# A change to a kernel

A Trainium2 kernel in raw Bass. Each change is traced through the code before it is run; then its result is given, and at the end why.

## The inputs

From the reference program:

~~~python
kernel_name = 'mk_recurrent_d2_jaxref_r4_5af280'
~~~

The reference program's inputs, by name, type and shape:

~~~text
L0_attn_x: float32 [2, 2048, 256]
L0_attn_W_Q: float32 [256, 256]
L0_attn_W_K: float32 [256, 256]
L0_attn_W_V: float32 [256, 256]
L0_attn_W_o: float32 [256, 256]
L0_ffn_centroids: float32 [8, 256]
L0_ffn_ln_g: float32 [8, 256]
L0_ffn_ln_b: float32 [8, 256]
L0_ffn_w1: float32 [8, 1024, 256]
L0_ffn_b1: float32 [8, 1024]
L0_ffn_w2: float32 [8, 256, 1024]
L0_ffn_b2: float32 [8, 256]
L1_attn_Wqkv: float32 [256, 768]
L1_attn_bqkv: float32 [768]
L1_attn_Wproj: float32 [256, 256]
L1_attn_bproj: float32 [256]
L1_ffn_norm_weight: float32 [256]
L1_ffn_gate_weight: bfloat16 [8, 256]
L1_ffn_gate_bias: bfloat16 [8]
L1_ffn_mlp1_weight: bfloat16 [8, 512, 256]
L1_ffn_mlp1_bias: bfloat16 [8, 512]
L1_ffn_mlp2_weight: bfloat16 [8, 256, 256]
L1_ffn_mlp2_bias: bfloat16 [8, 256]
~~~

## The kernel

This version passes the check below. Parts that the changes do not touch are left out, as marked.

~~~python
from contextlib import ExitStack
import numpy as np
import concourse.bass as bass
from concourse import mybir
F32 = mybir.dt.float32
BF16 = mybir.dt.bfloat16
I32 = mybir.dt.int32
U32 = mybir.dt.uint32
ALU = mybir.AluOpType
ACT = mybir.ActivationFunctionType
AX = mybir.AxisListType
P = 128
D = 256
KD = D // P
H = 16
DH = D // H
HG = 4
NG = H // HG
GW = HG * DH
S = 2048
# ... lines 21 to 27 stand in the diff
EPS = 1e-5
SLOT0 = 40
SLOT1 = 72
CH = 512
CT = CH // P
NC = S // CH
# ... lines 34 to 37 left out
C_ID, C_UP, C_MQ, C_MK, C_ONE, C_K128, C_SLOT, C_PICK = 0, 128, 256, 384, 512, 640, 704, 784
# ... lines 39 to 56 left out
class Core:
    def __init__(self, nc, stack):
        self.nc, self.stack, self.held = nc, stack, []
    def sb(self, name, shape, dt=F32, stack=None):
        return (stack or self.stack).enter_context(self.nc.sbuf_tensor(name, shape, dt))
    def ps(self, name, cols, dt=F32, stack=None):
        return (stack or self.stack).enter_context(self.nc.psum_tensor(name, [P, cols], dt))
    def sem(self, name):
        return self.stack.enter_context(self.nc.semaphore(name))
    def phase_sem(self, name):
        self.held.append(self.nc.alloc_semaphore(name))
        return self.held[-1]
    def end_phase(self):
        self.nc.clear_and_free_semaphores(self.held)
        self.held = []
        self.nc.all_engine_barrier()
    def dram(self, name, shape, dt=F32):
        return self.nc.dram_tensor(name, shape, dt).ap()
def bc(ap, axis, n):
    ap = ap.unsqueeze(axis)
    shape = list(ap.shape)
    shape[axis] = n
    return ap.to_broadcast(shape)
def load_constants(core, T):
    nc = core.nc
    T.cst = core.sb("cst", [P, C_COLS])
    T.idb = core.sb("idb", [P, P], BF16)
    T.mqb = core.sb("mqb", [P, P], BF16)
    T.mkb = core.sb("mkb", [P, P], BF16)
    T.zero = core.sb("zero", [P, D])
    T.idf = T.cst[:, C_ID:C_ID + P]
# ... lines 88 to 91 left out
        def _(sp):
            sp.dma_start(T.cst[:, :], T.cst_dram).then_inc(cst_in, 16)
        @block.gpsimd
        def _(pool):
            pool.memset(T.zero[:, :], 0.0).then_inc(zero_done, 1)
        @block.vector
        def _(dve):
            dve.wait_ge(cst_in, 16)
            dve.tensor_copy(T.idb[:, :], T.idf)
            dve.tensor_copy(T.mqb[:, :], T.cst[:, C_MQ:C_MQ + P])
            dve.tensor_copy(T.mkb[:, :], T.cst[:, C_MK:C_MK + P])
# ... lines 103 to 112 left out
def norm_project(core, T, L, x_dram, w_dram, X):
    nc = core.nc
    W3 = 3 * D
    NQ = 4
    TQ = NT // NQ
    NPAIR = NT // 2
    with ExitStack() as st:
        sb = lambda n, s, d=F32: core.sb(f"a{L}_{n}", s, d, st)
        ps = lambda n, c, d=F32: core.ps(f"a{L}_{n}", c, d, st)
        sem = lambda n: core.phase_sem(f"a{L}_{n}")
        w = sb("w", [P, KD, W3])
        cent = sb("cent", [P, KD, NE])
        bs = [sb(f"bs{k}", [P, NT, 6]) for k in range(2)]
# ... lines 126 to 133 left out
        psT = [ps(f"psT{u}", 512) for u in range(2)]
        psQ = [ps(f"psQ{u}", 1024) for u in range(2)]
        x_in = [sem(f"x_in{q}") for q in range(NQ)]
        w_in = sem("w_in")
        stat = sem("stat")
# ... lines 139 to 143 left out
        xn_kept = sem("xn_kept")
# ... lines 145 to 151 left out
        passed = sem("passed")
        X2 = X[:, :, :].rearrange("p t d -> p (t d)")
        aff2 = T.aff[:, :, :].rearrange("p t e -> p (t e)")
        xd = x_dram.rearrange("(t p) d -> p t d", p=P)
        if L:
            bias = sb("bias", [P, W3])
# ... lines 158 to 165 left out
            biased = sem("biased")
# ... lines 167 to 172 left out
            squared = sem("squared")
        def pairs(eng, lo, hi, body):
# ... lines 175 to 195 stand in the diff
                for q in range(NQ):
                    sp.dma_start(X[:, TQ * q:TQ * q + TQ, :], xd[:, TQ * q:TQ * q + TQ, :])\
                        .then_inc(x_in[q], 16)
                    if q == 0:
                        sp.dma_start(w[:, :, :], w_dram.rearrange("(k p) n -> p k n", p=P)).then_inc(w_in, 16)
                        if L == 0:
                            sp.dma_start(cent[:, :, :],
                                         T.cent_dram.rearrange("(k p) n -> p k n", p=P)).then_inc(w_in, 16)
                        else:
# ... lines 205 to 216 stand in the diff
                    sp.sem_inc(outq[0], 16)
                    sp.sem_inc(outq[1], 16)
                for q in range(NQ):
                    b = q * NB // NQ
# ... lines 221 to 227 stand in the diff
                                sp.wait_ge(left_act, n + 3)
                                sp.wait_ge(left_dve, n + 3)
                                sp.dma_start(dst, src).then_inc(out[u], 16)
                            else:
                                sp.wait_ge(biased, n + 3)
# ... lines 233 to 251 left out
            def _(dve):
# ... lines 253 to 258 left out
                    calls[0] += 1
                def invert(k, q):
# ... lines 261 to 292 stand in the diff
                        dve.tensor_scalar(xs[u][:, :], x_t, mu, rs, ALU.subtract, ALU.mult)\
                            .then_inc(xn_ready, 1)
                        dve.tensor_scalar(x_t, x_t, mu, rs, ALU.subtract, ALU.mult).then_inc(xn_kept, 1)
                        if L == 0:
                            dve.wait_ge(xn_ready, n + 1)
                            dve.sem_inc(passed, 1)
                            dve.bn_stats(bs[1][:, :, :].rearrange("p t s -> p (t s)")[:, bass.ds(n * 6, 6)],
                                         xs[u][:, :])
                def leave(p, v, q):
                    for u in range(2):
# ... lines 303 to 322 left out
                        sn = bc(bc(tab(sinT), 1, 2 * HG), 1, NG)
                        dve.tensor_tensor(m[:, 0], qk[:, :, :, :, 0], cs, ALU.mult)
                        dve.tensor_tensor(m[:, 1], qk[:, :, :, :, 1], sn, ALU.mult).then_inc(dve_mul, 1)
# ... lines 326 to 338 stand in the diff
                        with pool.Fori(0, TS // 2) as i:
                            for u in range(2):
                                n = b * TS + 2 * i + u
                                pool.wait_ge(biased, n + 3)
                                pool.wait_ge(outq[u], 16 * (b * TS // 2 + i) + 16)
# ... lines 344 to 358 left out
            def _(act):
                act.sem_inc(xT_ready, 2)
                act.sem_inc(squared if L else left_act, 2)
                def root(k, q):
# ... lines 363 to 375 stand in the diff
                        act.wait_ge(projected, n + 1)
                        act.copy(xT[2 * v + u][:, :], psT[u][:, 0:D]).then_inc(xT_ready, 1)
                def leave(p, v, q):
                    for u in range(2):
                        n = 2 * p + u
                        if L == 0:
                            act.wait_ge(projected, n + 5)
                            act.wait_ge(out[u], 16 * p + 16)
                            act.copy(qs[u][:, 0:512], psQ[u][:, 0:512]).then_inc(left_act, 1)
                        else:
                            act.wait_ge(xn_kept, n + 1)
                            act.activation(nf2[:, bass.ds(n * D, D)], X2[:, bass.ds(n * D, D)],
                                           ACT.Copy).then_inc(cast, 1)
                            act.wait_ge(cast, n + 1)
# ... lines 390 to 402 stand in the diff
                        pe.wait_ge(xT_ready, n + 1)
                        for k in range(KD):
                            t = pe.transpose(psT[u][:, k * P:k * P + P], xs[u][:, k * P:k * P + P], T.idf)
                        t.then_inc(transposed, 1)
                def project(p, v, q):
                    for u in range(2):
# ... lines 409 to 416 left out
                        for a, z in ((0, 512), (512, W3)):
                            for k in range(KD):
                                m = pe.matmul(psQ[u][:, a:z], lhs[:, k * P:k * P + P], w[:, k, a:z],
                                              start=(k == 0), stop=(k == KD - 1))
                        if L == 0:
                            for k in range(KD):
# ... lines 423 to 432 stand in the diff
    G = 4
    NGR = NT // G
    with ExitStack() as st:
        sb = lambda n, s, d=F32: core.sb(f"r_{n}", s, d, st)
        ps = lambda n, c, d=F32: core.ps(f"r_{n}", c, d, st)
        sem = lambda n: core.phase_sem(f"r_{n}")
# ... lines 439 to 446 left out
        psT = [ps(f"psT{u}", G * D, BF16) for u in range(2)]
# ... lines 448 to 456 left out
        left = sem("left")
        with nc.Block() as block:
            @block.sync
            def _(sp):
                sp.dma_start(nw[:, :], T.nw_dram.partition_broadcast(P)).then_inc(tab_in, 16)
                sp.dma_start(gw[:, :, :], T.gw_dram.rearrange("(k p) n -> p k n", p=P)).then_inc(tab_in, 16)
                sp.dma_start(gb[:, :], T.gb_dram.partition_broadcast(P)).then_inc(tab_in, 16)
# ... lines 464 to 483 left out
            def _(act):
                act.sem_inc(copied, 2)
                act.wait_ge(mean_ok, 1)
                act.activation(std[:, :], ms[:, :], ACT.Sqrt).then_inc(std_ok, 1)
                for g in range(NGR):
                    act.wait_ge(transposed, g + 1)
                    act.wait_ge(scored, g + 1)
                    act.copy(nT[g % 2][:, :], psT[g % 2][:, :]).then_inc(copied, 1)
# ... lines 492 to 515 left out
def route(core, T, L):
    nc = core.nc
    NCH = L + 1
    NV = NCH * NT
    NS = (SLOT1 if L else SLOT0) + 2
    with ExitStack() as st:
        sb = lambda n, s, d=F32: core.sb(f"t{L}_{n}", s, d, st)
        ps = lambda n, c, d=F32: core.ps(f"t{L}_{n}", c, d, st)
        sem = lambda n: core.phase_sem(f"t{L}_{n}")
# ... lines 525 to 531 left out
        over = sb("over", [P, NE, NV])
# ... lines 533 to 541 left out
        psS = ps("psS", 512)
        step = sem("step")
# ... lines 544 to 556 left out
                def then(ins):
                    done[0] += 1
                    ins.then_inc(step, 1)
                    dve.wait_ge(step, done[0])
# ... lines 561 to 612 left out
            def _(act):
                if L:
                    act.wait_ge(differ, 1)
                    act.activation(ex[:, 1, :], ex[:, 0, :], ACT.Exp).then_inc(expd, 1)
            @block.tensor
            def _(pe):
                pe.wait_ge(onehot, 1)
                flat = oh[:, :, :].rearrange("p t e -> p (t e)")
                pe.matmul(psR[:, 0:NV * NE], T.cst[:, C_UP:C_UP + P], flat, start=True, stop=True)
                pe.matmul(psS[:, 0:NV * NE], T.cst[:, C_ONE:C_ONE + P], flat, start=True, stop=True)\
                    .then_inc(ranked, 1)
            @block.gpsimd
            def _(pool):
                pool.wait_ge(placed, 1)
                pool.wait_ge(T.cleared[L], 16)
                for v in range(NV):
                    rows = T.nf[:, v % NT, :] if L else T.X[:, v, :]
                    pool.indirect_dma_start(
                        out=T.sorted_dram[L], out_offset=bass.IndirectOffsetOnAxis(ap=T.pos[:, v:v + 1], axis=0),
                        in_=rows, in_offset=None).then_inc(scattered, 16)
                pool.wait_ge(scattered, 16 * NV)
# ... lines 634 to 637 left out
        sb = lambda n, s, d=F32: core.sb(f"e0_{n}", s, d, st)
        ps = lambda n, c, d=F32: core.ps(f"e0_{n}", c, d, st)
        sem = lambda n: core.phase_sem(f"e0_{n}")
# ... lines 641 to 649 left out
        psT = ps("psT", 512)
# ... lines 651 to 654 left out
        x_in = [sem(f"x_in{u}") for u in range(2)]
# ... lines 656 to 667 left out
        xd = T.sorted_dram[0].rearrange("(s p) d -> s p d", p=P)
# ... lines 669 to 788 left out
def experts1(core, T):
    nc = core.nc
    with ExitStack() as st:
        sb = lambda n, s, d=F32: core.sb(f"e1_{n}", s, d, st)
        ps = lambda n, c, d=F32: core.ps(f"e1_{n}", c, d, st)
        sem = lambda n: core.phase_sem(f"e1_{n}")
        W = 2 * F1
        NPT = 3
        NP = SLOT1 // 2
        KF = F1 // P
        w1 = sb("w1", [P, NE, KD, W], BF16)
        w2 = sb("w2", [P, NE, KF, D], BF16)
# ... lines 801 to 803 left out
        warm = sb("warm", [P, 1])
# ... lines 805 to 821 left out
        x_in = [sem(f"x_in{u}") for u in range(2)]
# ... lines 823 to 829 left out
        step = sem("step")
# ... lines 831 to 837 left out
        xd = T.sorted_dram[1].rearrange("(n s p) d -> n p s d", p=P, s=2)
        yd = T.result_dram[1].rearrange("(n s p) d -> n p s d", p=P, s=2)
        pair_of = lambda ap, n: ap[n] if isinstance(n, int) else ap[bass.ds(n, 1)].rearrange("n p s d -> (n p) s d")
        def over_pairs(eng, lo, hi, body):
            with eng.Fori(0, (hi - lo) // 2) as q:
                for v in range(2):
                    body(2 * q + (lo + v), (lo + v) % 2)
        def uses(n, u):
            return 8 * (n - u)
        with nc.Block() as block:
# ... lines 848 to 857 left out
                def load(n, u):
                    sp.wait_ge(x_turned, n + 1)
                    sp.dma_start(xs[u][:, :, :], pair_of(xd, n)).then_inc(x_in[u], 16)
# ... lines 861 to 865 left out
            def _(pool):
                pool.memset(row[:, :], 0.0).then_inc(row_ok, 1)
                pool.wait_ge(row_ok, 1)
                pool.memset(row[0:1, :], 1.0).then_inc(row_ok, 1)
# ... lines 870 to 874 left out
                    def then(ins, k):
                        ins.then_inc(step, 1)
                        dve.wait_ge(step, 5 * n + k)
# ... lines 878 to 898 left out
                def copy_x(n, u):
                    act.wait_ge(x_turned, n + 3)
                    act.wait_ge(hidden, n + 1)
                    act.copy(xT[u][:, :, :, :].rearrange("p s k t -> p (s k t)"), psX[u][:, 0:2 * D])\
                        .then_inc(xT_ready, 1)
# ... lines 904 to 924 left out
                def body(n, u):
                    copy_x(n + 2, u)
                    sigmoid(n + 1)
                    copy_y(n - 1, 1 - u)
                    copy_a(n)
                    store_y(n - 1, 1 - u)
# ... lines 931 to 937 left out
            def _(pe):
# ... lines 939 to 974 left out
                def layer2(n, u):
# ... lines 976 to 978 left out
                    for s, e in enumerate(es):
                        dst = psY[u][:, s * D:s * D + D]
# ... lines 981 to 993 left out
                def body(n, u):
                    layer1(n + 1, 1 - u)
                    turn_x(n + 2, u)
                    layer2(n - 1, 1 - u)
                    turn_a(n, u)
                over_pairs(pe, 1, NP - 1, body)
                layer2(NP - 2, 0)
# ... lines 1001 to 1135 stand in the diff
                sp.dma_start(w[:, :, :], w_dram.rearrange("(k p) n -> p k n", p=P)).then_inc(w_in, 16)
                if L:
# ... lines 1138 to 1221 stand in the diff
def piece_tiles(c, i4, h, kc):
# ... lines 1223 to 1228 left out
RING = 3
# ... lines 1230 to 1242 left out
def attention_plan(kind):
# ... lines 1244 to 1251 left out
    scores = [("score", 0, c, j, h) for c in range(NC) for j in range(CT * (c + 1)) for h in range(HG)]
# ... lines 1253 to 1273 left out
        _, _, c, j, _ = scores[n]
# ... lines 1275 to 1303 left out
def attention(core, T, L, O):
    nc = core.nc
    first, head, body, tail = (Plan(k) for k in ("first", "head", "body", "tail"))
    with ExitStack() as st:
        sb = lambda n, s, d=F32: core.sb(f"s{L}_{n}", s, d, st)
        ps = lambda n, c, d=F32: core.ps(f"s{L}_{n}", c, d, st)
        sem = lambda n: core.phase_sem(f"s{L}_{n}")
# ... lines 1311 to 1314 left out
        va = [sb(f"va{u}", [P, TS, HG, 32]) for u in range(2)]
# ... lines 1316 to 1325 left out
        psS = [ps(f"psS{i}", CH) for i in range(RING)]
# ... lines 1327 to 1331 left out
        passed = sem("passed")
        split = sem("split")
        parts_ready = sem("parts_ready")
        staged = sem("staged")
# ... lines 1336 to 1367 left out
        def split_unit(eng, u, m, passed=None):
# ... lines 1369 to 1374 left out
            def then(ins):
                done[0] += 1
                ins.then_inc(split, 1)
                eng.wait_ge(split, 8 * m + done[0])
                if passed is not None:
                    eng.sem_inc(passed, 1)
# ... lines 1381 to 1394 left out
        with nc.Block() as block:
            @block.sync
            def _(sp):
                for m in range(2):
                    sp.wait_ge(staged, m + 1)
                    sp.dma_start(raw[m][:, :, :].rearrange("p t c -> p (t c)"), qd[m]).then_inc(loaded[m], 16)
                with sp.Fori(1, NU // 2) as i:
                    for u in range(2):
                        m = 2 * i + u
                        sp.wait_ge(staged, m + 1)
                        sp.dma_start(raw[u][:, :, :].rearrange("p t c -> p (t c)"),
                                     qd[bass.ds(m, 1)].rearrange("n p c -> (n p) c")).then_inc(loaded[u], 16)
# ... lines 1407 to 1551 left out
            def _(dve):
# ... lines 1553 to 1558 left out
                def emit(plan, n, u, bank0, before):
                    for step, bank in plan.steps:
# ... lines 1561 to 1580 left out
                        elif kind == "lift":
                            _, _, c, pair = step
# ... lines 1583 to 1590 left out
                        elif kind == "finish":
# ... lines 1592 to 1596 left out
                            dst = O2[:, bass.ds(m * (TS * GW) + c * CT * GW, CT * GW)]
# ... lines 1598 to 1602 left out
def build(nc, ins, out):
    with ExitStack() as stack:
        core = Core(nc, stack)
        class T:
            pass
        T.cst_dram, T.cos_dram, T.sin_dram = ins["cst"], ins["cos"], ins["sin"]
        T.cent_dram, T.w1_dram, T.w2_dram = ins["cent"], ins["w1"], ins["w2"]
        T.gb0_dram, T.b1_dram, T.b2_dram = ins["gb0"], ins["b1"], ins["b2"]
        T.bqkv_dram, T.bproj_dram = ins["bqkv"], ins["bproj"]
        T.nw_dram, T.gw_dram, T.gb_dram = ins["nw"], ins["gw"], ins["gb"]
# ... lines 1613 to 1619 stand in the diff
        load_constants(core, T)
        T.w1_in = core.sem("w1_in")
        T.w2_in = core.sem("w2_in")
        T.cleared = [core.sem("cleared0"), core.sem("cleared1")]
        T.aff = core.sb("aff", [P, NT, NE])
# ... lines 1625 to 1637 stand in the diff
            with ExitStack() as sx:
                T.X = core.sb("X0", [P, NT, D], F32, sx)
# ... lines 1640 to 1648 stand in the diff
            T.X = core.sb("X1", [P, NT, D], F32, st)
            T.nf = core.sb("nf", [P, NT, D], BF16, st)
            T.ss = core.sb("ss", [P, NT], F32, st)
            norm_project(core, T, 1, x1_dram, ins["wqkv1"], T.X)
# ... lines 1653 to 1661 stand in the diff
    import numpy as _np
# ... lines 1663 to 1668 left out
        return _np.ascontiguousarray(_np.stack(parts, axis=-2).reshape(q.shape[:-1] + (3 * D,)))
# ... lines 1670 to 1674 left out
    col = lambda t: t.reshape(NE, KD, P).transpose(2, 0, 1)
# ... lines 1676 to 1699 left out
    feed, ins = {}, {}
# ... lines 1701 to 1703 left out
        ins[name] = nc.dram_tensor("in_" + name, v.shape, _mybir.dt.from_np(v.dtype), kind="ExternalInput").ap()
# ... lines 1705 to 1708 left out
~~~

## The check

Each version is built for the chip and then run in the instruction-level simulator with its race detector on. The run must end, and the outputs must be finite and agree with the reference within bounds. A version can fail by a data race, a semaphore race, a deadlock, NaN or inf, wrong values, a read of memory that it has not written, or a refusal by the build. The simulator fills memory that was never written with NaN and refuses most reads of bytes that still belong to an earlier tile.

## Change 1, to the kernel above

~~~diff
--- before.py
+++ after.py
@@ -21,7 +21,7 @@
 NB = 2
 TS = S // P
 NT = NB * TS
-NU = NB * NG
+NU = NG * NB
 NE = 8
 F0 = 1024
 F1 = 256
@@ -175,21 +175,23 @@
             with eng.Fori(0, (hi - lo) // 2) as j:
                 for v in range(2):
                     body(2 * j + (lo + v), v)
-        def pipelined(eng, ahead, behind, between):
-            ahead(0, 0)
+        def pipelined(eng, ahead, behind, upcoming, over):
+            upcoming(0)
+            ahead(0, 0, 0)
             for q in range(NQ):
-                between(q, True)
                 lo, hi = NPAIR // NQ * q, NPAIR // NQ * (q + 1)
                 def body(p, v):
-                    ahead(p + 1, 1 - v)
+                    ahead(p + 1, 1 - v, q)
                     behind(p, v, q)
-                if q < NQ - 1:
-                    pairs(eng, lo, hi, body)
-                else:
-                    pairs(eng, lo, hi - 2, body)
-                    body(hi - 2, 0)
-                    behind(hi - 1, 1, q)
-                between(q, False)
+                pairs(eng, lo, hi - 2, body)
+                ahead(hi - 1, 1, q)
+                if q + 1 < NQ:
+                    upcoming(q + 1)
+                behind(hi - 2, 0, q)
+                if q + 1 < NQ:
+                    ahead(hi, 0, q + 1)
+                behind(hi - 1, 1, q)
+                over(q)
         with nc.Block() as block:
             @block.sync
             def _(sp):
@@ -205,12 +207,6 @@
                             sp.dma_start(bias[:, :], T.bqkv_dram.partition_broadcast(P)).then_inc(tab_in, 16)
                             sp.dma_start(cosT[:, :], T.cos_dram).then_inc(tab_in, 16)
                             sp.dma_start(sinT[:, :], T.sin_dram).then_inc(tab_in, 16)
-                if L == 0:
-                    for e in range(NE):
-                        sp.dma_start(T.w1[:, e, :, :], T.w1_dram[e].rearrange("(k p) f -> p k f", p=P))\
-                            .then_inc(T.w1_in, 16)
-                        sp.dma_start(T.w2[:, e, :, :], T.w2_dram[e].rearrange("(k p) d -> p k d", p=P))\
-                            .then_inc(T.w2_in, 16)
                 sp.sem_inc(out[0], 16)
                 sp.sem_inc(out[1], 16)
                 if L:
@@ -221,7 +217,7 @@
                     def store(p, v):
                         for u in range(2):
                             n = 2 * p + u
-                            dst = T.qkv[b * NG:b * NG + NG].rearrange("g p t c -> p g t c")[
+                            dst = T.qkv.rearrange("(g b) p t c -> b p g t c", b=NB)[b][
                                 :, :, bass.ds(n - b * TS, 1), :]
                             src = qs[u][:, :].rearrange("p (g t c) -> p g t c", g=NG, t=1)
                             if L == 0:
@@ -261,32 +257,35 @@
                     dve.wait_ge(std_ok[k], q + 1)
                     dve.reciprocal(quarter(rstd[k], q), quarter(std[k], q)).then_inc(rstd_ok[k], 1)
                     dve.wait_ge(rstd_ok[k], q + 1)
-                def first_norm(q):
-                    dve.wait_ge(x_in[q], 16)
-                    for t in range(TQ * q, TQ * q + TQ):
-                        dve.bn_stats(bs[0][:, t, :], X[:, t, :]).then_inc(stat, 1)
+                def upcoming(q):
+                    if q == 0:
+                        dve.wait_ge(x_in[0], 16)
+                        for t in range(TQ):
+                            dve.bn_stats(bs[0][:, t, :], X[:, t, :]).then_inc(stat, 1)
                     dve.wait_ge(stat, TQ * (q + 1))
                     rows(0, q)
                     invert(0, q)
+                    if q + 1 < NQ:
+                        dve.wait_ge(x_in[q + 1], 16)
                 def second_norm(q):
                     invert(1, q)
                     dve.wait_ge(xn_out, 16 * (q + 1))
                     for t in range(TQ * q, TQ * q + TQ):
                         dve.tensor_scalar(X[:, t, :], X[:, t, :], mean[1][:, t:t + 1], rstd[1][:, t:t + 1],
                                           ALU.subtract, ALU.mult)
-                def between(q, before):
-                    if before:
-                        if q + 1 < NQ:
-                            first_norm(q + 1)
-                    elif L == 0:
+                def over(q):
+                    if L == 0:
                         rows(1, q)
                         if q:
                             second_norm(q - 1)
                         if q == NQ - 1:
                             second_norm(q)
-                def norm(p, v):
+                def norm(p, v, q):
                     for u in range(2):
                         n = 2 * p + u
+                        if q + 1 < NQ:
+                            dve.bn_stats(bs[0][:, :, :].rearrange("p t s -> p (t s)")[
+                                :, bass.ds((n + TQ) * 6, 6)], X2[:, bass.ds((n + TQ) * D, D)]).then_inc(stat, 1)
                         dve.wait_ge(transposed, n + 1)
                         x_t = X2[:, bass.ds(n * D, D)]
                         mu, rs = mean[0][:, bass.ds(n, 1)], rstd[0][:, bass.ds(n, 1)]
@@ -326,13 +325,25 @@
                         dve.wait_ge(dve_mul, n + 1)
                         dve.tensor_tensor(o[:, :, :, :, 0], m[:, 0], m[:, 1], ALU.subtract)\
                             .then_inc(turned_even, 1)
-                first_norm(0)
                 if L:
                     dve.wait_ge(tab_in, 48)
-                pipelined(dve, norm, leave, between)
-            if L:
+                pipelined(dve, norm, leave, upcoming, over)
+            if L == 0:
                 @block.gpsimd
                 def _(pool):
+                    for e in range(NE):
+                        pool.wait_ge(xn_kept, NT // NE * e + 2)
+                        pool.dma_start(T.w1[:, e, :, :], T.w1_dram[e].rearrange("(k p) f -> p k f", p=P))\
+                            .then_inc(T.w1_in, 16)
+                        pool.dma_start(T.w2[:, e, :, :], T.w2_dram[e].rearrange("(k p) d -> p k d", p=P))\
+                            .then_inc(T.w2_in, 16)
+                    pool.dma_start(T.sorted_dram[0].rearrange("(s p) d -> p s d", p=P),
+                                   bc(T.zero[:, :], 1, SLOT0 + 2)).then_inc(T.cleared[0], 16)
+            else:
+                @block.gpsimd
+                def _(pool):
+                    pool.dma_start(T.sorted_dram[1].rearrange("(s p) d -> p s d", p=P),
+                                   bc(T.zero[:, 0:D // 2].bitcast(BF16), 1, SLOT1 + 2)).then_inc(T.cleared[1], 16)
                     pool.sem_inc(turned_odd, 2)
                     pool.wait_ge(tab_in, 48)
                     for b in range(NB):
@@ -363,13 +374,10 @@
                     act.wait_ge(var_ok[k], q + 1)
                     act.activation(std[k][:, TQ * q:TQ * q + TQ], var[k][:, TQ * q:TQ * q + TQ], ACT.Sqrt)\
                         .then_inc(std_ok[k], 1)
-                def between(q, before):
-                    if before:
-                        if q + 1 < NQ:
-                            root(0, q + 1)
-                    elif L == 0:
+                def over(q):
+                    if L == 0:
                         root(1, q)
-                def copy_x(p, v):
+                def copy_x(p, v, q):
                     for u in range(2):
                         n = 2 * p + u
                         act.wait_ge(transposed, n + 3)
@@ -390,13 +398,12 @@
                             act.wait_ge(squared, n + 1)
                             act.activation(sq[u][:, :], nf2[:, bass.ds(n * D, D)], ACT.Square,
                                            accum_out=T.ss[:, bass.ds(n, 1)]).then_inc(squared, 1)
-                root(0, 0)
-                pipelined(act, copy_x, leave, between)
+                pipelined(act, copy_x, leave, lambda q: root(0, q), over)
             @block.tensor
             def _(pe):
                 pe.sem_inc(transposed, 2)
                 pe.sem_inc(projected, 4)
-                def turn(p, v):
+                def turn(p, v, q):
                     for u in range(2):
                         n = 2 * p + u
                         pe.wait_ge(xn_ready, n + 1)
@@ -423,10 +430,8 @@
                                 m = pe.matmul(psQ[u][:, W3:W3 + NE], lhs[:, k * P:k * P + P],
                                               cent[:, k, :], start=(k == 0), stop=(k == KD - 1))
                         m.then_inc(projected, 1)
-                def between(q, before):
-                    if before and q == 0:
-                        pe.wait_ge(w_in, 16 if L else 32)
-                pipelined(pe, turn, project, between)
+                pe.wait_ge(w_in, 16 if L else 32)
+                pipelined(pe, turn, project, lambda q: None, lambda q: None)
         core.end_phase()
 def scores_of_layer1(core, T):
     nc = core.nc
@@ -1001,135 +1006,53 @@
                 turn_a(NP - 1, 1)
                 layer2(NP - 1, 1)
         core.end_phase()
-def gate(core, T, L):
-    nc = core.nc
-    with ExitStack() as st:
-        sb = lambda n, s, d=F32: core.sb(f"g{L}_{n}", s, d, st)
-        sem = lambda n: core.phase_sem(f"g{L}_{n}")
-        R = 4
-        xn = [sb(f"xn{u}", [P, D]) for u in range(R)]
-        ya = [sb(f"ya{u}", [P, D]) for u in range(R)]
-        yb = [sb(f"yb{u}", [P, D]) for u in range(R)]
-        va = [sb(f"va{u}", [P, D]) for u in range(R)]
-        vb = [sb(f"vb{u}", [P, D]) for u in range(R)]
-        hb = [sb(f"hb{u}", [P, 2, D], BF16) for u in range(R)]
-        fo = [sb(f"fo{u}", [P, D], BF16 if L else F32) for u in range(R)]
-        go = [sb(f"go{u}", [P, D]) for u in range(R)]
-        al = sb("al", [P, NT])
-        be = sb("be", [P, NT])
-        xn_in = [sem(f"xn_in{u}") for u in range(R)]
-        y_in = [sem(f"y_in{u}") for u in range(R)]
-        g_out = [sem(f"g_out{u}") for u in range(R)]
-        alpha_ok = sem("alpha_ok")
-        beta_ok = sem("beta_ok")
-        step = sem("step")
-        mixed = sem("mixed")
-        gated = sem("gated")
-        xd = T.xn_dram.rearrange("(t p) d -> t p d", p=P)
-        gd = T.gate_dram.rearrange("(t p) d -> t p d", p=P)
-        NR = NT // R
-        with nc.Block() as block:
-            @block.sync
-            def _(sp):
-                for t in range(NT):
-                    u = t % R
-                    if t >= R:
-                        sp.wait_ge(mixed, t - R + 1)
-                    sp.dma_start(xn[u][:, :], xd[t]).then_inc(xn_in[u], 16)
-                    if t >= R - 1:
-                        v = t - R + 1
-                        sp.wait_ge(gated, v + 1)
-                        sp.dma_start(gd[v], go[v % R][:, :]).then_inc(g_out[v % R], 16)
-                for v in range(NT - R + 1, NT):
-                    sp.wait_ge(gated, v + 1)
-                    sp.dma_start(gd[v], go[v % R][:, :]).then_inc(g_out[v % R], 16)
-                for u in range(R):
-                    sp.wait_ge(g_out[u], 16 * NR)
-            @block.gpsimd
-            def _(pool):
-                for t in range(NT):
-                    u = t % R
-                    if t >= R:
-                        pool.wait_ge(mixed, t - R + 1)
-                    for c in range(L + 1):
-                        v = c * NT + t
-                        pool.indirect_dma_start(
-                            out=(yb if c else ya)[u][:, :], out_offset=None, in_=T.result_dram[L],
-                            in_offset=bass.IndirectOffsetOnAxis(ap=T.pos[:, v:v + 1], axis=0))\
-                            .then_inc(y_in[u], 16)
-            @block.vector
-            def _(dve):
-                done = [0]
-                def then(ins):
-                    done[0] += 1
-                    ins.then_inc(step, 1)
-                    dve.wait_ge(step, done[0])
-                if L == 0:
-                    dve.wait_ge(alpha_ok, 1)
-                    dve.tensor_scalar(be[:, :], al[:, :], -1.0, 1.0, ALU.mult, ALU.add).then_inc(beta_ok, 1)
-                    dve.wait_ge(beta_ok, 1)
-                for t in range(NT):
-                    u = t % R
-                    k = t // R + 1
-                    dve.wait_ge(xn_in[u], 16 * k)
-                    dve.wait_ge(y_in[u], 16 * (L + 1) * k)
-                    if t >= R:
-                        dve.wait_ge(gated, t - R + 1)
-                    if L == 0:
-                        then(dve.tensor_tensor(va[u][:, :], xn[u][:, :], ya[u][:, :], ALU.add))
-                        then(dve.tensor_scalar(vb[u][:, :], xn[u][:, :], be[:, t:t + 1], None, ALU.mult))
-                        dve.scalar_tensor_tensor(fo[u][:, :], va[u][:, :], al[:, t:t + 1], vb[u][:, :],
-                                                 ALU.mult, ALU.add).then_inc(mixed, 1)
-                    else:
-                        then(dve.tensor_scalar(va[u][:, :], yb[u][:, :], T.top[:, 1, t:t + 1], None, ALU.mult))
-                        dve.tensor_copy(hb[u][:, 1, :], xn[u][:, :])
-                        then(dve.scalar_tensor_tensor(hb[u][:, 0, :], ya[u][:, :], T.top[:, 0, t:t + 1],
-                                                      va[u][:, :], ALU.mult, ALU.add))
-                        dve.tensor_tensor(fo[u][:, :], hb[u][:, 0, :], hb[u][:, 1, :], ALU.add)\
-                            .then_inc(mixed, 1)
-            @block.scalar
-            def _(act):
-                if L == 0:
-                    act.activation(al[:, :], T.top[:, 0, :], ACT.Sigmoid).then_inc(alpha_ok, 1)
-                for t in range(NT):
-                    u = t % R
-                    act.wait_ge(mixed, t + 1)
-                    if t >= R:
-                        act.wait_ge(g_out[u], 16 * (t // R))
-                    act.activation(go[u][:, :], fo[u][:, :], ACT.Silu).then_inc(gated, 1)
-        core.end_phase()
 def combine(core, T, L, O, x_dram, w_dram, out_dram):
     nc = core.nc
+    NPAIR = NT // 2
     with ExitStack() as st:
         sb = lambda n, s, d=F32: core.sb(f"c{L}_{n}", s, d, st)
         ps = lambda n, c, d=F32: core.ps(f"c{L}_{n}", c, d, st)
         sem = lambda n: core.phase_sem(f"c{L}_{n}")
+        two = lambda n, d=F32: [sb(f"{n}{v}", [P, 2, D], d) for v in range(2)]
         w = sb("w", [P, KD, D])
         bias = sb("bias", [P, D])
-        x = [sb(f"x{u}", [P, D]) for u in range(2)]
-        g = [sb(f"g{u}", [P, D]) for u in range(2)]
-        os_ = [sb(f"os{u}", [P, D]) for u in range(2)]
-        oT = [sb(f"oT{u}", [P, D]) for u in range(2)]
-        s0 = [sb(f"s0{u}", [P, D]) for u in range(2)]
-        s1 = [sb(f"s1{u}", [P, D]) for u in range(2)]
-        r = [sb(f"r{u}", [P, D]) for u in range(2)]
-        psT = [ps(f"psT{u}", 512) for u in range(2)]
-        psS = [ps(f"psS{u}", 512) for u in range(2)]
-        passed = sem("passed")
+        x, xn, ya, yb = two("x"), two("xn"), two("ya"), two("yb")
+        va2, vb2 = two("va"), two("vb")
+        hb2 = [sb(f"hb{v}", [P, 2, 2, D], BF16) for v in range(2)]
+        fo = two("fo", BF16 if L else F32)
+        g = two("g")
+        os_, oT = two("os"), two("oT")
+        s0, s1 = two("s0"), two("s1")
+        r = two("r")
+        al = sb("al", [P, NT])
+        be = sb("be", [P, NT])
+        warm = sb("warm", [P, 1])
+        psT = [ps(f"psT{v}", 512) for v in range(2)]
+        psS = [ps(f"psS{v}", 512) for v in range(2)]
         w_in = sem("w_in")
-        xg_in = [sem(f"xg_in{u}") for u in range(2)]
+        x_in = [sem(f"x_in{v}") for v in range(2)]
+        y_in = [sem(f"y_in{v}") for v in range(2)]
+        alpha_ok = sem("alpha_ok")
+        step = sem("step")
+        mixed = sem("mixed")
+        gated = sem("gated")
         staged = sem("staged")
         turned = sem("turned")
         oT_ready = sem("oT_ready")
         product = sem("product")
         biased = sem("biased")
-        gated = sem("gated")
+        multiplied = sem("multiplied")
         added = sem("added")
-        out = [sem(f"out{u}") for u in range(2)]
-        xd = x_dram.rearrange("(t p) d -> t p d", p=P)
-        gd = T.gate_dram.rearrange("(t p) d -> t p d", p=P)
-        od = out_dram.rearrange("(t p) d -> t p d", p=P)
-        tile = lambda ap, n: ap[bass.ds(n, 1)].rearrange("t p d -> (t p) d")
+        out = [sem(f"out{v}") for v in range(2)]
+        pair = lambda ap, p: ap.rearrange("(t p) d -> p t d", p=P)[:, bass.ds(2 * p, 2), :]
+        uses = lambda p, v: 8 * (p - v)
+        def over_pairs(eng, depth, body):
+            alone = depth + depth % 2
+            with eng.Fori(0, (NPAIR - alone) // 2) as j:
+                for v in range(2):
+                    body(2 * j + v, v, alone)
+            for p in range(NPAIR - alone, NPAIR):
+                body(p, p % 2, NPAIR - 1 - p)
         with nc.Block() as block:
             @block.sync
             def _(sp):
@@ -1138,84 +1061,149 @@
                     sp.dma_start(bias[:, :], T.bproj_dram.partition_broadcast(P)).then_inc(w_in, 16)
                 sp.sem_inc(out[0], 16)
                 sp.sem_inc(out[1], 16)
-                with sp.Fori(0, NT // 2) as i:
-                    for u in range(2):
-                        n = 2 * i + u
-                        sp.wait_ge(added, n + 1)
-                        sp.dma_start(x[u][:, :], tile(xd, n)).then_inc(xg_in[u], 16)
-                        sp.dma_start(g[u][:, :], tile(gd, n)).then_inc(xg_in[u], 16)
-                for u in range(2):
-                    sp.wait_ge(out[u], 16 * (NT // 2 + 1))
+                def load(p, v):
+                    sp.wait_ge(added, p + 1)
+                    sp.dma_start(x[v][:, :, :], pair(x_dram, p)).then_inc(x_in[v], 16)
+                    sp.wait_ge(mixed, p + 1)
+                    sp.dma_start(xn[v][:, :, :], pair(T.xn_dram, p)).then_inc(x_in[v], 16)
+                def body(p, v, left):
+                    sp.wait_ge(added, p + 3)
+                    sp.dma_start(pair(out_dram, p), r[v][:, :, :]).then_inc(out[v], 16)
+                    if left >= 2:
+                        load(p + 2, v)
+                load(0, 0)
+                load(1, 1)
+                over_pairs(sp, 2, body)
+                for v in range(2):
+                    sp.wait_ge(out[v], 16 * (NPAIR // 2 + 1))
             @block.gpsimd
             def _(pool):
-                for b in range(NB):
-                    with pool.Fori(0, TS // 2) as i:
+                for t in range(NT):
+                    p, u = t // 2, t % 2
+                    pool.wait_ge(mixed, p + 1)
+                    for c in range(L + 1):
+                        k = c * NT + t
+                        pool.indirect_dma_start(
+                            out=(yb if c else ya)[p % 2][:, u, :], out_offset=None, in_=T.result_dram[L],
+                            in_offset=bass.IndirectOffsetOnAxis(ap=T.pos[:, k:k + 1], axis=0))\
+                            .then_inc(y_in[p % 2], 16)
+            @block.vector
+            def _(dve):
+                dve.sem_inc(mixed, 2)
+                dve.sem_inc(biased, 2)
+                dve.sem_inc(added, 2)
+                NSTEP = 3 if L else 2
+                def mix(p, v):
+                    va, vb, hb = va2[v], vb2[v], hb2[v]
+                    def then(ins, k):
+                        ins.then_inc(step, 1)
+                        if k:
+                            dve.wait_ge(step, NSTEP * p + k)
+                    dve.wait_ge(x_in[v], 2 * uses(p, v) + 32)
+                    dve.wait_ge(y_in[v], 2 * (L + 1) * uses(p, v) + 32 * (L + 1))
+                    col = lambda t, u: t[:, bass.ds(2 * p + u, 1)]
+                    if L == 0:
+                        then(dve.tensor_tensor(va[:, :, :], xn[v][:, :, :], ya[v][:, :, :], ALU.add), 0)
+                        dve.tensor_scalar(vb[:, 0, :], xn[v][:, 0, :], col(be, 0), None, ALU.mult)
+                        then(dve.tensor_scalar(vb[:, 1, :], xn[v][:, 1, :], col(be, 1), None, ALU.mult), 2)
+                        dve.wait_ge(gated, p + 1)
                         for u in range(2):
-                            n = b * TS + 2 * i + u
-                            pool.wait_ge(turned, n + 1)
-                            pool.sem_inc(passed, 1)
-                            src = O[:, b * NG:(b + 1) * NG, :, :].rearrange("p g t c -> p g (t c)")[
-                                :, :, bass.ds((2 * i + u) * GW, GW)]
-                            pool.tensor_copy(os_[u][:, :].rearrange("p (g c) -> p g c", g=NG), src)\
-                                .then_inc(staged, 1)
+                            m = dve.scalar_tensor_tensor(fo[v][:, u, :], va[:, u, :], col(al, u), vb[:, u, :],
+                                                         ALU.mult, ALU.add)
+                        m.then_inc(mixed, 1)
+                    else:
+                        top = T.top[:, :, :].rearrange("p c t -> p (c t)")
+                        w0 = lambda u: top[:, bass.ds(2 * p + u, 1)]
+                        w1 = lambda u: top[:, bass.ds(2 * p + u + NT, 1)]
+                        dve.tensor_scalar(va[:, 0, :], yb[v][:, 0, :], w1(0), None, ALU.mult)
+                        then(dve.tensor_scalar(va[:, 1, :], yb[v][:, 1, :], w1(1), None, ALU.mult), 0)
+                        then(dve.tensor_scalar(hb[:, 1], xn[v][:, :, :], 0.0, None, ALU.add), 2)
+                        dve.scalar_tensor_tensor(hb[:, 0, 0, :], ya[v][:, 0, :], w0(0), va[:, 0, :],
+                                                 ALU.mult, ALU.add)
+                        then(dve.scalar_tensor_tensor(hb[:, 0, 1, :], ya[v][:, 1, :], w0(1), va[:, 1, :],
+                                                      ALU.mult, ALU.add), 3)
+                        dve.wait_ge(gated, p + 1)
+                        dve.tensor_tensor(fo[v][:, :, :], hb[:, 0], hb[:, 1], ALU.add).then_inc(mixed, 1)
+                def finish(p, v):
+                    dve.wait_ge(product, p + 3)
+                    dve.wait_ge(gated, p + 3)
+                    scores = psS[v][:, :].rearrange("p (t d) -> p t d", t=2)
+                    if L:
+                        dve.tensor_tensor(s0[v][:, :, :], scores, bc(bias[:, :], 1, 2), ALU.add).then_inc(biased, 1)
+                        dve.wait_ge(biased, p + 3)
+                        dve.tensor_tensor(s1[v][:, :, :], s0[v][:, :, :], g[v][:, :, :], ALU.mult)\
+                            .then_inc(multiplied, 1)
+                        dve.wait_ge(multiplied, p + 1)
+                    else:
+                        dve.tensor_tensor(s1[v][:, :, :], scores, g[v][:, :, :], ALU.mult).then_inc(biased, 1)
+                        dve.wait_ge(biased, p + 3)
+                    dve.wait_ge(out[v], uses(p, v) + 16)
+                    dve.tensor_tensor(r[v][:, :, :], s1[v][:, :, :], x[v][:, :, :], ALU.add).then_inc(added, 1)
+                def body(p, v, left):
+                    if left >= 1:
+                        mix(p + 1, 1 - v)
+                    finish(p, v)
+                if L == 0:
+                    dve.wait_ge(alpha_ok, 1)
+                    dve.tensor_scalar(be[:, :], al[:, :], -1.0, 1.0, ALU.mult, ALU.add).then_inc(alpha_ok, 1)
+                    dve.wait_ge(alpha_ok, 2)
+                else:
+                    dve.wait_ge(w_in, 32)
+                mix(0, 0)
+                over_pairs(dve, 1, body)
+            @block.scalar
+            def _(act):
+                act.sem_inc(oT_ready, 2)
+                act.sem_inc(gated, 2)
+                if L == 0:
+                    act.activation(al[:, :], T.top[:, 0, :], ACT.Sigmoid).then_inc(alpha_ok, 1)
+                act.activation(warm[:, :], T.cst[:, C_ONE:C_ONE + 1], ACT.Silu)
+                def stage(p, v):
+                    act.wait_ge(turned, p + 1)
+                    src = O[:, :, :, :].rearrange("p g t c -> p g (t c)")[:, :, bass.ds(p * (2 * GW), 2 * GW)]
+                    act.activation(os_[v][:, :, :].rearrange("p t (g c) -> p g t c", g=NG),
+                                   src.rearrange("p g (t c) -> p g t c", t=2), ACT.Copy).then_inc(staged, 1)
+                def ahead(p, v):
+                    act.wait_ge(turned, p + 3)
+                    act.wait_ge(product, p + 1)
+                    act.copy(oT[v][:, :, :].rearrange("p t d -> p (t d)"), psT[v][:, :]).then_inc(oT_ready, 1)
+                    act.wait_ge(mixed, p + 3)
+                    act.wait_ge(added, p + 1)
+                    act.activation(g[v][:, :, :], fo[v][:, :, :], ACT.Silu).then_inc(gated, 1)
+                def body(p, v, left):
+                    if left >= 2:
+                        stage(p + 2, v)
+                    if left >= 1:
+                        ahead(p + 1, 1 - v)
+                stage(0, 0)
+                stage(1, 1)
+                ahead(0, 0)
+                over_pairs(act, 2, body)
             @block.tensor
             def _(pe):
                 pe.sem_inc(turned, 2)
                 pe.sem_inc(product, 2)
                 pe.wait_ge(w_in, 32 if L else 16)
-                with pe.Fori(0, NT // 2) as i:
-                    for u in range(2):
-                        n = 2 * i + u
-                        pe.wait_ge(staged, n + 1)
-                        pe.wait_ge(oT_ready, n + 1)
+                def turn(p, v):
+                    pe.wait_ge(staged, p + 1)
+                    pe.wait_ge(oT_ready, p + 1)
+                    for t in range(2):
                         for k in range(KD):
-                            t = pe.transpose(psT[u][:, k * P:k * P + P], os_[u][:, k * P:k * P + P], T.idf)
-                        t.then_inc(turned, 1)
-                    for u in range(2):
-                        n = 2 * i + u
-                        pe.wait_ge(oT_ready, n + 3)
-                        pe.wait_ge(biased, n + 1)
+                            c = (t * KD + k) * P
+                            m = pe.transpose(psT[v][:, c:c + P], os_[v][:, t, k * P:k * P + P], T.idf)
+                    m.then_inc(turned, 1)
+                def body(p, v, left):
+                    if left >= 1:
+                        turn(p + 1, 1 - v)
+                    pe.wait_ge(oT_ready, p + 3)
+                    pe.wait_ge(biased, p + 1)
+                    for t in range(2):
                         for k in range(KD):
-                            m = pe.matmul(psS[u][:, 0:D], oT[u][:, k * P:k * P + P], w[:, k, :],
+                            m = pe.matmul(psS[v][:, t * D:t * D + D], oT[v][:, t, k * P:k * P + P], w[:, k, :],
                                           start=(k == 0), stop=(k == KD - 1))
-                        m.then_inc(product, 1)
-            @block.vector
-            def _(dve):
-                dve.sem_inc(biased, 2)
-                dve.sem_inc(added, 2)
-                if L:
-                    dve.wait_ge(w_in, 32)
-                with dve.Fori(0, NT // 2) as i:
-                    for u in range(2):
-                        n = 2 * i + u
-                        dve.wait_ge(product, n + 3)
-                        dve.wait_ge(xg_in[u], 32 * i + 32)
-                        if L:
-                            dve.tensor_tensor(s0[u][:, :], psS[u][:, 0:D], bias[:, :], ALU.add)\
-                                .then_inc(biased, 1)
-                            dve.wait_ge(biased, n + 3)
-                            dve.tensor_tensor(s1[u][:, :], s0[u][:, :], g[u][:, :], ALU.mult)\
-                                .then_inc(gated, 1)
-                            dve.wait_ge(gated, n + 1)
-                        else:
-                            dve.tensor_tensor(s1[u][:, :], psS[u][:, 0:D], g[u][:, :], ALU.mult)\
-                                .then_inc(biased, 1)
-                            dve.wait_ge(biased, n + 3)
-                        dve.wait_ge(out[u], 16 * i + 16)
-                        dve.tensor_tensor(r[u][:, :], s1[u][:, :], x[u][:, :], ALU.add).then_inc(added, 1)
-            @block.scalar
-            def _(act):
-                act.sem_inc(oT_ready, 2)
-                with act.Fori(0, NT // 2) as i:
-                    for u in range(2):
-                        n = 2 * i + u
-                        act.wait_ge(turned, n + 3)
-                        act.wait_ge(product, n + 1)
-                        act.copy(oT[u][:, :], psT[u][:, 0:D]).then_inc(oT_ready, 1)
-                    for u in range(2):
-                        n = 2 * i + u
-                        act.wait_ge(added, n + 3)
-                        act.dma_start(tile(od, n), r[u][:, :]).then_inc(out[u], 16)
+                    m.then_inc(product, 1)
+                turn(0, 0)
+                over_pairs(pe, 1, body)
         core.end_phase()
 def unit_maxima():
     return [(c, i4, h, kc) for c in range(NC) for i4 in range(CT) for h in range(HG) for kc in range(c + 1)]
@@ -1613,7 +1601,6 @@
         T.m1_dram, T.m2_dram, T.mb1_dram, T.mb2_dram = ins["m1"], ins["m2"], ins["mb1"], ins["mb2"]
         T.qkv = core.dram("qkv", [NU, P, TS, 3 * GW])
         T.xn_dram = core.dram("xn", [NT * P, D])
-        T.gate_dram = core.dram("gatev", [NT * P, D])
         x1_dram = core.dram("x1", [NT * P, D])
         T.sorted_dram = [core.dram("sorted0", [(SLOT0 + 2) * P, D]), core.dram("sorted1", [(SLOT1 + 2) * P, D], BF16)]
         T.result_dram = [core.dram("result0", [SLOT0 * P, D]), core.dram("result1", [SLOT1 * P, D])]
@@ -1625,13 +1612,6 @@
         T.pos = core.sb("pos", [P, 2 * NT], U32)
         T.eid = core.sb("eid", [P, SLOT1 + 2], I32)
         T.top = core.sb("top", [P, 2, NT])
-        with nc.Block() as block:
-            @block.scalar
-            def _(act):
-                act.dma_start(T.sorted_dram[0].rearrange("(s p) d -> p s d", p=P),
-                              bc(T.zero[:, :], 1, SLOT0 + 2)).then_inc(T.cleared[0], 16)
-                act.dma_start(T.sorted_dram[1].rearrange("(s p) d -> p s d", p=P),
-                              bc(T.zero[:, 0:D // 2].bitcast(BF16), 1, SLOT1 + 2)).then_inc(T.cleared[1], 16)
         with ExitStack() as st:
             T.w1 = core.sb("w1", [P, NE, KD, F0], F32, st)
             T.w2 = core.sb("w2", [P, NE, F0 // P, D], F32, st)
@@ -1640,9 +1620,8 @@
                 norm_project(core, T, 0, ins["x"], ins["wqkv0"], T.X)
                 route(core, T, 0)
             experts0(core, T)
-        gate(core, T, 0)
         with ExitStack() as st:
-            O = core.sb("O0", [P, NU, TS, GW], F32, st)
+            O = core.sb("O0", [P, NG, NT, GW], F32, st)
             attention(core, T, 0, O)
             combine(core, T, 0, O, ins["x"], ins["wo0"], x1_dram)
         with ExitStack() as st:
@@ -1653,9 +1632,8 @@
             scores_of_layer1(core, T)
             route(core, T, 1)
         experts1(core, T)
-        gate(core, T, 1)
         with ExitStack() as st:
-            O = core.sb("O1", [P, NU, TS, GW], F32, st)
+            O = core.sb("O1", [P, NG, NT, GW], F32, st)
             attention(core, T, 1, O)
             combine(core, T, 1, O, x1_dram, ins["wo1"], out)
 def kernel(**inputs):
~~~

### Trace

1. Hunks in diff order.
- `NU = NG * NB`: same value, 8.
- `pipelined`: new order of `ahead`/`behind`, with `upcoming(q)` and `over(q)`.
- `sync` of norm_project: the loads of `T.w1`, `T.w2` leave; the store into `T.qkv` is indexed "(g b)".
- `vector`: `bn_stats` of later tiles moves into `norm`; touches `bs[0]`, `stat`, `x_in`.
- `gpsimd`: for L=0 loads `T.w1`, `T.w2` behind `xn_kept` and clears `sorted_dram[0]`; for L=1 clears `sorted_dram[1]`.
- `scalar`, `tensor`: follow the new `pipelined`.
- `gate` goes; `combine` absorbs it, with pair buffers, `psT`, `psS` and new semaphores.
- `build`: no `gate_dram`, no clearing block, O is `[P, NG, NT, GW]`.

2. Coverage in `pipelined`. NPAIR=16, NQ=4, so q=0 has lo=0, hi=4. `pairs(eng, 0, 2, body)` is one trip: `ahead(1)`, `behind(0)`, `ahead(2)`, `behind(1)`. Then `ahead(3)`, `upcoming(1)`, `behind(2)`, `ahead(4,0,1)`, `behind(3)`, `over(0)`. With q=3, hi=16: `ahead(15)`, `behind(14)`, `behind(15)`. Each pair is done once on each side, with parities kept and its own q.

3. Are statistics ready in time? TQ=8. `upcoming(0)` issues 8 with `.then_inc(stat, 1)`. Quarter 0 norms n=0..7 add tiles 8..15, so `stat`=16 before `upcoming(1)`, which waits for 16. Quarter 2 brings it to 32, and `upcoming(3)` waits for 32. Quarter 3 adds none. X of tiles 8..15 is covered by `dve.wait_ge(x_in[q + 1], 16)` at the end of `upcoming(0)`. The raw X is read before its own norm rewrites it, an upcoming call earlier. Calls of `rows` come in the old order (0,0),(0,1),(1,0),(0,2), so its left-out counter sees the same sequence.

4. Can `upcoming(1)` lock? DVE has issued norm(3), then waits for `std_ok[0]` from ACT's `root(0,1)`. ACT first needs leave(1) and copy_x(3). The latter waits `transposed` up to 10, meaning turn(3), and `projected` up to 8, meaning project(1) (4+4). PE does project(1) before turn(3); project(1) needs the leave of pair 0, issued earlier on DVE and ACT. Nothing needs leave(2), which stands behind the wait. No cycle. The PE wait on `w_in` moves ahead of turn(0), but that load depends on no PE work.

5. Pool, L=0: the last wait is `xn_kept` >= 4*7+2=30, of 32 increments. `T.w1_in` and `T.w2_in` still get eight increments of 16 each, on semaphores outside the phase, so `end_phase` does not clear them. The readers' waits in experts0 are left out; totals are unchanged. `T.zero` comes from load_constants, an earlier phase. Route waits `pool.wait_ge(T.cleared[L], 16)` before scattering, which holds for both layers. No cast: fp32 to fp32, and bf16 bits to bf16, and Pool may issue plain DMAs. The larger clear has 128*74=9472 rows, 592 per engine. The Trainium skill warns that too many descriptors overrun the 16 KiB per partition carveout; at 16 bytes, 592 are 9472 bytes, which does not suggest an overrun.

6. Unit order. The store goes to unit g*NB+b, tile n-b*TS. Attention writes O at `m * (TS * GW)`; for m=2g+b that is g*NT*GW + b*TS*GW, exactly `[NG, NT, GW]`. In `stage`, p=9 picks tiles 18 and 19, i.e. b=1, t=2,3, into `os_` with column g*64+c, as w expects. The layout closes. ACT sees partition plus three free dimensions.

7. `over_pairs`. Depths 1 and 2 both give alone=2: a Fori of 7 trips, p=0..13, left=2; then p=14 with left 1 and p=15 with left 0. SP loads p+2 up to 15; DVE mixes up to 15; ACT stages up to 15 and runs ahead(15,1) at p=14; PE turns 15 at p=14. All complete.

8. Input counts. `x_in[v]` gains 32 per use; mix waits 16(p-v)+32: p=0 32, p=2 64, p=15 256. `y_in[v]` gains 2(L+1)*16 per pair; the wait is 16(L+1)(p-v)+32(L+1): for L=1, p=2, 128. Both are full totals, and the next use of the same semaphore is issued only after `mixed` >= p+3, behind that wait. Partial completion of several DMAs therefore cannot satisfy it early.

9. Could buffers be reused too soon? `mixed` starts at 2, so p+1 means mix(p-2) finished: that frees `xn`, `ya`, `yb`. `added` p+1 means finish(p-2): that frees `x` and `g`. `gated` p+1 frees `fo`. `turned` p+1 frees `os_`, `product` p+1 frees `oT`, `oT_ready` p+1 frees `psT`, `biased` p+1 frees `psS`. `out[v]` at 8(p-v)+16 frees `r`: p=2 needs 32, the first store. The end wait is 16*9, with eight stores plus the 16.

10. DVE read-after-write. L=0: `step` gains 2 per mix, waited at 2p+2; the unmarked `vb[:, 0, :]` precedes the marked one on the strict FIFO engine. L=1: three increments, waits at 3p+2 and 3p+3, before `va` and before `hb` are read. `s0` waits `biased` p+3, `s1` waits `multiplied` p+1 or `biased`. `be` is read after `alpha_ok` >= 2. Is `alpha_ok` a mixed-increment race? ACT gives the first; DVE adds the second only after waiting for 1, so neither wait can be met otherwise.

11. Lock in combine? DVE mix(0), mix(1), finish(0). finish(0) needs `product` 3 and `gated` 3. ACT ahead(0) needs turn(0) and `mixed` 3; PE needs `staged` 2 and then `oT_ready` 3, and ACT stages 0 and 1 first. Middle: mix(p+1) needs x of p+1, whose load waits only finish(p-1), already issued; its `gated` p+2 is ahead(p-1), already needed by finish(p-1). ACT ahead(p+1) wants mix(p+1) and `added` p+2, both before finish(p). Last: finish(15) needs ahead(15) and PE body(15), both reached.

12. PSUM: four one-bank tensors. The second half's `start` in `psS[v]` clears the bank's bits, not data, and the first half's group is closed by then, so its sums survive. fp32 transposes fill four 128-column pieces, overwriting. DVE takes one PSUM input per instruction. Pool touches only SBUF and DRAM.

13. Values and space. L=1: `xn + 0.0` rounded to bf16 equals the old copy; products are in the same order. `top` column 2p+u+NT is the second choice. `T.pos`, `T.top` and `T.xn_dram` of layer 0 are read before the layer 1 phases rewrite them. Combine buffers are near 60 KiB beside 32 KiB of O: ample.

14. Weighing: no fault found. The riskiest new access is the `bn_stats` read of tile n+8 from X inside the loop, closed by `dve.wait_ge(x_in[q + 1], 16)`; next is the reuse of `fo`, closed by `dve.wait_ge(gated, p + 1)`. Residual doubt lies with the left-out waits on `T.w1_in` and the Pool-issued clears. The forecast is a pass.

Verdict before the run: it passes the check (chance of passing: 85 in 100).

### Result

The version passed the check.

## Why change 1 passed

A near version failed with a data race:

~~~text
RaceCondition: Single-core race (core 0)
WRITE(c0_va) without proper synchronization with prior op READ(c0_va) which is DVE instruction #1965, but this WRITE is only synchronized with DVE instructions through #1964.
Prior Instruction I-14275 : DVE TensorScalarPtr wait:S[c0_gated]>=1 out=[dt.float32@c0_fo0_set:[[512, 128], [1, 256]]] in=[dt.float32@c0_va_set:[[512, 128], [1, 256]], dt.float32@c0_al_set:[[32, 128], [1, 1]], dt.float32@c0_vb_set:[[512, 128], [1, 256]]] op0=AluOpType.mult reverse0=False op1=AluOpType.add reverse1=False apply_transpose=False is_tensor_scalar_addr=False is_scalar_tensor_tensor=True is_tensor_tensor_scan=False negate_second_output=False 
[cut]
~~~

From that version to this one:

~~~diff
--- before.py
+++ after.py
@@ -1018,10 +1018,10 @@
         bias = sb("bias", [P, D])
         x, xn, ya, yb = two("x"), two("xn"), two("ya"), two("yb")
-        va, vb = sb("va", [P, 2, D]), sb("vb", [P, 2, D])
-        hb = sb("hb", [P, 2, 2, D], BF16)
+        va2, vb2 = two("va"), two("vb")
+        hb2 = [sb(f"hb{v}", [P, 2, 2, D], BF16) for v in range(2)]
         fo = two("fo", BF16 if L else F32)
         g = two("g")
         os_, oT = two("os"), two("oT")
-        s0, s1 = sb("s0", [P, 2, D]), sb("s1", [P, 2, D])
+        s0, s1 = two("s0"), two("s1")
         r = two("r")
         al = sb("al", [P, NT])
@@ -1095,4 +1095,5 @@
                 NSTEP = 3 if L else 2
                 def mix(p, v):
+                    va, vb, hb = va2[v], vb2[v], hb2[v]
                     def then(ins, k):
                         ins.then_inc(step, 1)
@@ -1129,14 +1130,14 @@
                     scores = psS[v][:, :].rearrange("p (t d) -> p t d", t=2)
                     if L:
-                        dve.tensor_tensor(s0[:, :, :], scores, bc(bias[:, :], 1, 2), ALU.add).then_inc(biased, 1)
+                        dve.tensor_tensor(s0[v][:, :, :], scores, bc(bias[:, :], 1, 2), ALU.add).then_inc(biased, 1)
                         dve.wait_ge(biased, p + 3)
-                        dve.tensor_tensor(s1[:, :, :], s0[:, :, :], g[v][:, :, :], ALU.mult)\
+                        dve.tensor_tensor(s1[v][:, :, :], s0[v][:, :, :], g[v][:, :, :], ALU.mult)\
                             .then_inc(multiplied, 1)
                         dve.wait_ge(multiplied, p + 1)
                     else:
-                        dve.tensor_tensor(s1[:, :, :], scores, g[v][:, :, :], ALU.mult).then_inc(biased, 1)
+                        dve.tensor_tensor(s1[v][:, :, :], scores, g[v][:, :, :], ALU.mult).then_inc(biased, 1)
                         dve.wait_ge(biased, p + 3)
                     dve.wait_ge(out[v], uses(p, v) + 16)
-                    dve.tensor_tensor(r[v][:, :, :], s1[:, :, :], x[v][:, :, :], ALU.add).then_inc(added, 1)
+                    dve.tensor_tensor(r[v][:, :, :], s1[v][:, :, :], x[v][:, :, :], ALU.add).then_inc(added, 1)
                 def body(p, v, left):
                     if left >= 1:
~~~

The case is decided by reuse on one queue. In layer 0 each `mix` writes `va` and ends with reads of it. In the near version one `va` served every pair, and `mix(1)` directly follows `mix(0)`. The message names a WRITE of `c0_va` against the READ in I-14275, a `scalar_tensor_tensor` into `c0_fo0`. The write was synchronized only through DVE #1964 and the read is #1965. The writer is not named; likely it is the first `tensor_tensor` of `mix(1)`. The rule, from the message, is that DVE queue order alone is not accepted between a read and a later overwrite.

In the passing version `va, vb, hb = va2[v], vb2[v], hb2[v]` moves reuse to `mix(p)` after `mix(p-2)`. `mix(p)` opens with `dve.wait_ge(x_in[v], ...)`; its `xn` load was issued behind `sp.wait_ge(mixed, p + 1)`, which means `mix(p-2)` completed. `finish(p-2)` waits for the same completion through `gated`.

`s1` is alike: `finish(p)` waits `gated` p+3, and that `ahead(p)` waited `added` p+1, so `finish(p-2)` is done. A single `s1` would need `finish(p-1)` done before `finish(p)` writes it. For every pair but the last, `mix(p+1)` gives that, since its `x_in` wait covers a load issued behind `added` p+2. In layer 0 `finish(15)` has no such `mix` before it, so there a single `s1` would have lacked the wait (in layer 1 the `biased` wait before `s1` is written covers it); not run, since the message stops at `va`. A single `s0` was already covered by the `multiplied` wait. The skill pages measure same-engine read-after-write as unsafe, but not this overwrite, so chip harm in the near version is unclear.

The trace in hindsight. The forecast was right. Step 9 came closest, but its list of freed buffers omits `va`, `vb`, `hb`, `s0` and `s1`, the ones the near version kept single; of these the message shows `va` at fault. Step 10 treats them only as read-after-write, so the real risk was not closed. One false step, 11: "whose load waits only finish(p-1)"; `load(p+1)` also has `sp.wait_ge(mixed, p + 1)`, which is `mixed` >= p+2, `mix(p-1)`. That is harmless for the lock argument and is the very wait that protects `va2`. Step 5 rested on left-out waits in experts0 and an estimate for the carveout; step 3 on the left-out counter in `rows`. The pass settles both for the simulator only.

To carry over. When separate loops are fused into a pipeline on one engine, list every scratch buffer, including those only that engine touches, and find a completion wait between its last read and its next write.
